# A change to a kernel

A Trainium2 kernel in raw Bass. Each change is traced through the code before it is run; then its result is given, and at the end why.

## The inputs

From the reference program:

~~~python
kernel_name = 'mk_recurrent_d1_jaxref_r8_073b31'
_drawn_inputs = setup_inputs
def setup_inputs(seed: int=0):
    np.random.seed(seed)
    _w = jnp.asarray
    def _L0_attn_setup():
        import jax, jax.numpy as jnp
        import numpy as np
        D_MODEL = 256
        NHEAD = 16
        LN_EPS = 1e-05
        key = jax.random.key(seed)
        ks = jax.random.split(key, 6)
        scale = 1.0 / np.sqrt(D_MODEL)
        return {'x': jax.random.normal(ks[0], (4, 512, D_MODEL), dtype=jnp.float32), 'Wq': jax.random.normal(ks[1], (D_MODEL, D_MODEL), dtype=jnp.float32) * scale, 'Wv': jax.random.normal(ks[2], (D_MODEL, D_MODEL), dtype=jnp.float32) * scale, 'Wg': jax.random.normal(ks[3], (D_MODEL, D_MODEL), dtype=jnp.float32) * scale, 'Wo': jax.random.normal(ks[4], (D_MODEL, D_MODEL), dtype=jnp.float32) * scale, 'beta': jnp.full((NHEAD,), -0.2, dtype=jnp.float32), 'ln_g': jnp.ones((D_MODEL,), dtype=jnp.float32), 'ln_b': jnp.zeros((D_MODEL,), dtype=jnp.float32)}
    _L0_attn_in = _L0_attn_setup()
    def _L0_ffn_setup():
        import jax, jax.numpy as jnp
        import numpy as np
        NUM_EXPERTS = 8
        TOP_K = 2
        key = jax.random.key(seed)
        ks = jax.random.split(key, 5)
        B, L, D, H = (2, 256, 256, 512)
        return {'layer_input': jax.random.normal(ks[0], (B, L, D), jnp.float32), 'router_weight': jax.random.normal(ks[1], (NUM_EXPERTS, D), jnp.float32) * 0.02, 'w_in': jax.random.normal(ks[2], (NUM_EXPERTS, 2 * H, D), jnp.float32) * 0.02, 'w_out': jax.random.normal(ks[3], (NUM_EXPERTS, D, H), jnp.float32) * 0.02, 'bias': jax.random.normal(ks[4], (D,), jnp.float32) * 0.02}
    _L0_ffn_in = _L0_ffn_setup()
    _d = {'L0_attn_x': _L0_attn_in['x'], 'L0_attn_Wq': _L0_attn_in['Wq'], 'L0_attn_Wv': _L0_attn_in['Wv'], 'L0_attn_Wg': _L0_attn_in['Wg'], 'L0_attn_Wo': _L0_attn_in['Wo'], 'L0_attn_beta': _L0_attn_in['beta'], 'L0_attn_ln_g': _L0_attn_in['ln_g'], 'L0_attn_ln_b': _L0_attn_in['ln_b'], 'L0_ffn_router_weight': _L0_ffn_in['router_weight'], 'L0_ffn_w_in': _L0_ffn_in['w_in'], 'L0_ffn_w_out': _L0_ffn_in['w_out'], 'L0_ffn_bias': _L0_ffn_in['bias']}
    _x0 = _d['L0_attn_x']
    _d['L0_attn_x'] = jax.random.normal(jax.random.fold_in(jax.random.key(seed), 1), (8, 512, 256), dtype=_x0.dtype)
    del _x0
    return _d
def setup_inputs(seed=0):
    import zlib
    import numpy as np
    out = dict(_drawn_inputs(seed))
    spreads = {'L0_attn_beta': (-0.20000000298023224, 0.6),
     'L0_attn_ln_g': (1.0, 0.6),
     'L0_attn_ln_b': (0.0, 0.8)}
    factors = {'L0_attn_Wq': 6.976,
     'L0_attn_Wv': 6.883,
     'L0_attn_Wg': 7.312,
     'L0_attn_Wo': 6.877,
     'L0_ffn_router_weight': 8.0,
     'L0_ffn_w_in': 8.0,
     'L0_ffn_w_out': 8.0,
     'L0_ffn_bias': 37.82}
    for name, (base, spread) in spreads.items():
        noise = np.random.default_rng([zlib.crc32(name.encode()), seed]).standard_normal(out[name].shape)
        drawn = base * np.exp(spread * noise) if base else spread * noise
        out[name] = jnp.asarray(drawn.astype(out[name].dtype))
    for name, factor in factors.items():
        out[name] = (out[name] * factor).astype(out[name].dtype)
    return out
~~~

## The kernel

This version passes the check below. Parts that the changes do not touch are left out, as marked.

~~~python
from contextlib import ExitStack
import numpy as np
import concourse.bass as bass
from concourse import mybir
F32, F16, I32 = mybir.dt.float32, mybir.dt.float16, mybir.dt.int32
ALU, ACT, AX = mybir.AluOpType, mybir.ActivationFunctionType, mybir.AxisListType
P = 128
B, S, D = 8, 512, 256
T = B * S
NT = T // P
KD = D // P
TPC = S // P
CH = B
# ... lines 14 to 21 stand in the diff
META = 4
ROW = D + META
EW = KD * 2 * HID + KH * D
EARLY = CH - 2
PIECES = 4
# ... lines 27 to 32 stand in the diff
GROUPS = 2
GT = NT // GROUPS
GC = CH // GROUPS
WSCALE = 16.0
EPS = 1e-5
MASKED = -3.0e38
ROWS_OUT = TOPK * T
NO_ROW = float(ROWS_OUT + 1)
# ... lines 41 to 43 left out
def repeat(eng, peeled, end, stride, body):
    for i in range(0, peeled, stride):
        body(i)
    with eng.Fori(peeled, end - stride + 1, stride) as i:
        body(i)
def build(nc, x, wq, wv, wg, wo, beta, ln_g, ln_b, router, w_exp, bias, out):
    ctx = ExitStack()
    with ctx:
        def sb(name, shape, dt=F32):
            return ctx.enter_context(nc.sbuf_tensor(name, shape, dt))
        def sem(name):
            return ctx.enter_context(nc.semaphore(name))
        slots_dram = nc.dram_tensor("slots_dram", (SLOTS, ROW), F32).ap()
        y_dram = nc.dram_tensor("y_dram", (ROWS_OUT, D), F32).ap()
        w_raw = sb("w_raw", [P, E * EW])
        w_hi = w_raw[:, 0:E * EW // 2].bitcast(F16)
        w_lo = w_raw[:, E * EW // 2:E * EW].bitcast(F16)
        xst = w_raw[:, E * EW - NT * D:E * EW].rearrange("p (t d) -> p t d", d=D)
        rows_raw = sb("rows_raw", [P, NT * ROW])
# ... lines 63 to 66 left out
        WORK = 5 * KD * S + STAGES * PIECE
        work = sb("work", [P, WORK])
        at = [0]
        def part(raw, words):
            at[0] += words
            return raw[:, at[0] - words:at[0]]
        def recurrence_buffers(raw):
            n = KD * S
            return (part(raw, n).rearrange("p (m n) -> p m n", m=KD),
                    part(raw, n).rearrange("p (m n) -> p m n", m=KD),
                    part(raw, n // 2).bitcast(F16).rearrange("p (m n) -> p m n", m=KD),
                    part(raw, n // 2).bitcast(F16).rearrange("p (m n) -> p m n", m=KD))
        z = part(work, KD * S).rearrange("p (j d) -> p j d", d=D)
        gate = part(work, KD * S).rearrange("p (m n) -> p m n", m=KD)
        x_early = work[:, at[0]:WORK].rearrange("p (t d) -> p t d", d=D)
        early_buffers = recurrence_buffers(work)
        wst = part(work, STAGES * PIECE).rearrange("p (s n) -> p s n", s=STAGES)
# ... lines 84 to 102 stand in the diff
                for _ in range(CH)]
        x_late = part(w_raw, (CH - X_EARLY) * TPC * D).rearrange("p (t d) -> p t d", d=D)
        late_buffers = recurrence_buffers(w_raw)
        assert at[0] <= E * EW
        res = [a[:, :, 0, :] for a in y_in]
        def x_of(c):
            return (x_early[:, c * TPC:(c + 1) * TPC, :] if c < X_EARLY else
                    x_late[:, (c - X_EARLY) * TPC:(c - X_EARLY + 1) * TPC, :])
        at[0] = (E - 3) * EW // 2
# ... lines 112 to 123 left out
        blk_s, blk_row_f, blk_e8 = [routing((BLOCKS,), "b") for _ in range(3)]
        tok_row = routing((NT,), "t")
        blk_of = routing((BLOCKS,), "b")
        top, least, pos = [[routing((NT,), "t") for c in range(TOPK)] for _ in range(3)]
        th = routing((NT,), "t")
        not_before = routing((P,), "k", dt=F16, words=P // 2)
        ones16 = routing((P,), "k", dt=F16, words=P // 2)
        n_blk_i = routing((E,), "e", dt=I32)
        n_e, n_blk, blk_end, region, base = [routing((E,), "e") for _ in range(5)]
# ... lines 133 to 139 stand in the diff
        cols = sb("cols", [P, 4, KD])
        neg_half = sb("neg_half", [P, TPC])
        spare = sb("spare", [P, 7])
# ... lines 143 to 152 stand in the diff
        AB = [bankA, bankB]
# ... lines 154 to 161 stand in the diff
        rt_loaded, wat_loaded, cols_loaded, bias_loaded = map(
            sem, ("rt_loaded", "wat_loaded", "cols_loaded", "bias_loaded"))
        wst_loaded = [sem(f"wst_loaded{i}") for i in range(STAGES)]
        consts, pool_step = sem("consts"), sem("pool_step")
        rt_hi, rt_split = sem("rt_hi"), sem("rt_split")
        lam_th, lam_ready, bias_halved = sem("lam_th"), sem("lam_ready"), sem("bias_halved")
        wat_hi_ready, wat_lo_ready = sem("wat_hi_ready"), sem("wat_lo_ready")
        bn_done, x_var, x_rstd, x_norm = map(sem, ("bn_done", "x_var", "x_rstd", "x_norm"))
        xt_ps, xt_hi_ready, xt_lo_ready = map(sem, ("xt_ps", "xt_hi_ready", "xt_lo_ready"))
        logits_done, route_step, chosen_ready, ranks_done = map(
            sem, ("logits_done", "route_step", "chosen_ready", "ranks_done"))
        tops_ready, th_ready, routed = map(sem, ("tops_ready", "th_ready", "routed"))
        blocks_ready, rows_scattered, pads_filled = map(
            sem, ("blocks_ready", "rows_scattered", "pads_filled"))
        v_ps, q_ps, g_ps, yt_ps, zt_ps, o_ps = map(
            sem, ("v_ps", "q_ps", "g_ps", "yt_ps", "zt_ps", "o_ps"))
        states_ready, prod_ready, ybn_done, y_var, y_rstd, z_ready = map(
            sem, ("states_ready", "prod_ready", "ybn_done", "y_var", "y_rstd", "z_ready"))
        w_ready, gate_ready, p_ready, p_hi_ready, p_lo_ready, s_ready = map(
# ... lines 181 to 193 stand in the diff
        stored = sem("stored")
        x_v = x.rearrange("(t p) d -> p t d", p=P)
        out_v = out.rearrange("(t p) d -> p t d", p=P)
        y_v = y_dram.rearrange("(t p c) d -> p t c d", p=P, c=TOPK)
        slots_v = slots_dram.rearrange("(n p) r -> p n r", p=P)
        w_exp_v = w_exp.rearrange("p (n w) -> p n w", w=PIECE)
        block = ctx.enter_context(nc.Block())
        @block.sync
        def _(sp):
            def load_x(g):
                for i in range(2):
                    if not isinstance(g, int) or g >= 2:
                        sp.wait_ge(x_loaded[i], g * 8)
                    sp.dma_start(xst[:, bass.ds(g * TPC + i * TPC, TPC), :],
                                 x_v[:, bass.ds(g * TPC + i * TPC, TPC), :]).then_inc(x_loaded[i], 16)
            repeat(sp, 2, CH, 2, load_x)
            def load_w(c):
                for i in range(PIECES):
                    if not isinstance(c, int) or c * PIECES + i >= STAGES:
                        sp.wait_ge(w_lo_ready, c * PIECES + (i + 1 - STAGES))
                    sp.dma_start(wst[:, i % STAGES, :], w_exp_v[:, bass.ds(c * PIECES + i, 1), :].rearrange(
                        "p a w -> p (a w)")).then_inc(wst_loaded[i % STAGES], 16)
# ... lines 216 to 252 stand in the diff
                if c < X_POOL:
                    sp.wait_ge(pool_added, c + 1)
                else:
                    sp.wait_ge(dve_added, c + 1 - X_POOL)
                sp.dma_start(out_v[:, c * TPC:(c + 1) * TPC, :], res[c]).then_inc(stored, 16)
            sp.wait_ge(stored, 16 * CH)
        @block.gpsimd
        def _(pool):
            n = [0]
            def step(ins):
                n[0] += 1
                ins.then_inc(pool_step, 1)
                pool.wait_ge(pool_step, n[0])
# ... lines 266 to 278 left out
            def rstd(i, var_ready, count, out_ready):
# ... lines 280 to 283 left out
                pool.tensor_tensor(stat[i][:, 2, :], stat[i][:, 2, :], stat[i][:, 1, :],
                                   ALU.mult).then_inc(out_ready, 1)
# ... lines 286 to 303 left out
            def scatter(first, end):
                for a in range(first, end):
                    slot, row = scatters[a]
                    if a % (TOPK * GT) == 0:
                        pool.wait_ge(routed, a // (TOPK * GT) + 1)
                    pool.indirect_dma_start(
                        out=slots_dram, out_offset=bass.IndirectOffsetOnAxis(slot, 0),
                        in_=row, in_offset=None,
                        bounds_check=SLOTS - 1, oob_is_err=False).then_inc(rows_scattered, 16)
            done = SCATTERS_FIRST
            scatter(0, done)
            for c in range(EARLY):
                if c >= 1:
                    pool.wait_ge(z_ready, c)
                rstd(0, y_var, c + 1, y_rstd)
                end = min(done + SCATTERS_EACH, N_SCATTERS)
# ... lines 320 to 366 stand in the diff
                pool.tensor_tensor(res[c], res[c], x_of(c), ALU.add).then_inc(pool_added, 1)
            def sum_y(c):
                pool.wait_ge(y_loaded[c], 16)
                pool.tensor_tensor(res[c], y_in[c][:, :, 0, :], y_in[c][:, :, 1, :], ALU.add)\
                    .then_inc(pool_sum, 1)
            for c in range(EARLY, CH):
                pool.wait_ge(z_ready, c)
                rstd(0, y_var, c + 1, y_rstd)
                if c == EARLY:
# ... lines 376 to 380 left out
        def _(act):
            act.dma_start(rt_st[:, :, :], router).then_inc(rt_loaded, 16)
# ... lines 383 to 390 left out
            act.activation(rt[:, :, 0, :], rt_st[:, :, :], ACT.Copy, scale=WSCALE).then_inc(rt_hi, 1)
            def norm_x(g):
                i = g % AHEAD
                act.wait_ge(x_rstd, g + 1)
                for j in range(g * TPC, (g + 1) * TPC):
                    last = act.activation(rows[:, j, 0:D], xst[:, j, :], ACT.Identity,
                                          bias=stat[i][:, 2, j % TPC:j % TPC + 1],
                                          scale=stat[i][:, 1, j % TPC:j % TPC + 1])
                last.then_inc(x_norm, 1)
            def high_xt(g, i):
                act.wait_ge(xt_ps, g + 1)
                act.activation(xnT[:, g, 0:KD, :], AB[i][:, :, :], ACT.Copy).then_inc(xt_hi_ready, 1)
            def route_gates(g):
                tiles = slice(g * GT, (g + 1) * GT)
                act.wait_ge(tops_ready, g + 1)
                act.activation(th[:, tiles], th[:, tiles], ACT.Tanh, scale=0.5 / WSCALE).then_inc(th_ready, 1)
            norm_x(0)
            act.wait_ge(cols_loaded, 48)
            act.activation(cols[:, 3, :], cols[:, 0, :], ACT.Tanh, scale=0.5).then_inc(lam_th, 1)
# ... lines 410 to 420 left out
            def affine(c, buffers=early_buffers):
                _, w, _, _ = buffers
                act.wait_ge(zt_ps, c)
                if not isinstance(c, int) or c >= 2:
                    act.wait_ge(p_lo_ready, KD * (c - 1))
                for m in range(KD):
                    act.activation(w[:, m, :], bankD[:, m, :], ACT.Identity, bias=cols[:, 2, m:m + 1],
                                   scale=cols[:, 1, m:m + 1]).then_inc(w_ready, 1)
            def split_p(c, buffers=early_buffers):
                _, w, p_hi, _ = buffers
                if not isinstance(c, int) or c >= 2:
                    act.wait_ge(o_ps, c - 1)
                for m in range(KD):
                    act.wait_ge(p_ready, KD * (c - 1) + m + 1)
                    act.activation(p_hi[:, m, :], w[:, m, :], ACT.Copy).then_inc(p_hi_ready, 1)
            def convert_w(c, i):
                act.wait_ge(wst_loaded[i % STAGES], c * (PIECES // STAGES * 16) + (i // STAGES * 16 + 16))
                act.activation(w_hi[:, bass.ds((c * PIECES + i) * PIECE, PIECE)], wst[:, i % STAGES, :],
                               ACT.Copy, scale=WSCALE).then_inc(w_hi_ready, 1)
            def keep_s(c):
                act.wait_ge(o_ps, c)
                act.activation(s_all[:, bass.ds(c * TPC - TPC, TPC), :].rearrange("p t d -> p (t d)"),
                               bankC[:, :, :].rearrange("p a b -> p (a b)"), ACT.Copy,
                               scale=1.0 / WSCALE).then_inc(s_ready, 1)
            def silu_moe(*chunks):
                for c in chunks:
# ... lines 447 to 450 left out
                    act.activation(res[c], res[c], ACT.Silu).then_inc(moe_silu, 1)
            def recur(c, convert=True, between=(), buffers=early_buffers, last_early=False):
# ... lines 453 to 459 left out
                act.activation(gate, bankC[:, :, :], ACT.Silu, scale=1.0 / WSCALE).then_inc(gate_ready, 1)
# ... lines 461 to 469 left out
                for j in range(TPC):
                    last = act.activation(z[:, j, :], bankD[:, j // 2, j % 2 * D:j % 2 * D + D],
                                          ACT.Identity, bias=stat[0][:, 2, j:j + 1],
                                          scale=stat[0][:, 1, j:j + 1])
                last.then_inc(z_ready, 1)
                if later:
                    keep_s(c)
            def high_slots(b, i, first):
                act.wait_ge(slot_t_ps, b + 1)
# ... lines 479 to 509 stand in the diff
            split_p(CH, late_buffers)
            silu_moe(*range(len(SUMS_POOL) + 1, CH))
        @block.vector
        def _(dve):
            n = [0]
# ... lines 515 to 532 left out
            def low_xt(g, i):
                dve.wait_ge(xt_hi_ready, g + 1)
                dve.tensor_tensor(xnT[:, g, KD:2 * KD, :], AB[i][:, :, :], xnT[:, g, 0:KD, :],
                                  ALU.subtract).then_inc(xt_lo_ready, 1)
# ... lines 537 to 539 left out
            dve.scalar_tensor_tensor(rt[:, :, 1, :], rt_st[:, :, :], WSCALE, rt[:, :, 0, :],
                                     ALU.mult, ALU.subtract).then_inc(rt_split, 1)
# ... lines 542 to 546 left out
            def choose(g):
                tiles = slice(g * GT, (g + 1) * GT)
# ... lines 549 to 563 left out
                dve.tensor_tensor(chosen[:, g, :, :].rearrange("p e t -> p t e"), oh[0][:, tiles, :],
                                  oh[1][:, tiles, :], ALU.add).then_inc(chosen_ready, 1)
# ... lines 566 to 574 left out
            def place(g):
                tiles = slice(g * GT, (g + 1) * GT)
# ... lines 577 to 589 left out
                dve.tensor_scalar(rows[:, tiles, D + 2], th[:, tiles], -0.5 / WSCALE, 0.5 / WSCALE,
                                  ALU.mult, ALU.add).then_inc(routed, 1)
                if g == 0:
                    step(dve.tensor_tensor(base[:, :], region[:, :], run[:, 0, :, GT - 1], ALU.add))
            for g in range(CH):
# ... lines 595 to 597 left out
                if g == GC:
                    choose(0)
                    dve.wait_ge(wat_hi_ready, 1)
                    dve.scalar_tensor_tensor(wat_lo[:, :, :, :], wat_st, WSCALE, wat_hi[:, :, :, :],
                                             ALU.mult, ALU.subtract).then_inc(wat_lo_ready, 1)
# ... lines 603 to 606 left out
            def count_blocks():
# ... lines 608 to 612 left out
                step(dve.tensor_tensor_scan(blk_end[:, :], seg[:, 0, 1:E + 1], n_blk[:, :], 0.0,
                                            ALU.mult, ALU.add))
            def list_blocks():
                by_block = [P, BLOCKS, E]
                step(dve.tensor_tensor(blk_le[:, :, :], blk_end[:, :].unsqueeze(1).to_broadcast(by_block),
                                       blk_of[:, :].unsqueeze(2).to_broadcast(by_block), ALU.is_le))
                dve.tensor_tensor(blk_n[:, :, :], blk_le[:, :, :],
                                  n_blk[:, :].unsqueeze(1).to_broadcast(by_block), ALU.mult)
                step(dve.tensor_reduce(blk_e8[:, :], blk_le[:, :, :], AX.X, ALU.add))
                step(dve.tensor_reduce(blk_s[:, :], blk_n[:, :, :], AX.X, ALU.add))
# ... lines 623 to 634 stand in the diff
                states, _, _, _ = buffers
                later = not isinstance(c, int) or c >= 1
                dve.wait_ge(v_ps, c + 1)
                if later:
                    dve.wait_ge(yt_ps, c)
                for m in range(KD):
                    last = dve.tensor_tensor_scan(states[:, m, :], cols[:, 3, m:m + 1].to_broadcast([P, S]),
                                                  bankA[:, m, :], 0.0, ALU.mult, ALU.add)
# ... lines 643 to 648 left out
                dve.scalar_tensor_tensor(states, bankB[:, :, :], 1.0 / WSCALE ** 2, states,
                                         ALU.mult, ALU.mult).then_inc(prod_ready, 1)
# ... lines 651 to 671 left out
                for i in range(PIECES if convert else 0):
                    dve.wait_ge(w_hi_ready, c * PIECES + (i + 1))
                    piece = bass.ds((c * PIECES + i) * PIECE, PIECE)
                    dve.scalar_tensor_tensor(w_lo[:, piece], wst[:, i % STAGES, :], WSCALE, w_hi[:, piece],
                                             ALU.mult, ALU.subtract).then_inc(w_lo_ready, 1)
            def times_gate(c, buffers):
                _, w, p_hi, p_lo = buffers
                for m in range(KD):
# ... lines 680 to 682 left out
                    dve.tensor_tensor(w[:, m, :], w[:, m, :], gate[:, m, :], ALU.mult).then_inc(p_ready, 1)
                for m in range(KD):
                    dve.wait_ge(p_hi_ready, KD * (c - 1) + m + 1)
                    dve.tensor_tensor(p_lo[:, m, :], w[:, m, :], p_hi[:, m, :], ALU.subtract)\
                       .then_inc(p_lo_ready, 1)
            repeat(dve, 2, EARLY, 1, recur)
            dve.wait_ge(rows_scattered, 16 * N_SCATTERS)
            def low_slots(b, i):
# ... lines 691 to 731 stand in the diff
                   .then_inc(moe_sum, 1)
            def finish(c):
                dve.wait_ge(moe_silu, c + 1)
                if c < CH - 1:
                    dve.wait_ge(s_ready, c + 1)
                    dve.tensor_tensor(res[c], res[c], s_all[:, c * TPC:(c + 1) * TPC, :], ALU.mult)\
# ... lines 738 to 743 left out
            def add_x(c):
                dve.wait_ge(gated, c + 1)
                dve.wait_ge(x_early_loaded, 16 * X_EARLY)
                dve.wait_ge(x_late_loaded, 16)
                dve.tensor_tensor(res[c], res[c], x_of(c), ALU.add).then_inc(dve_added, 1)
# ... lines 749 to 764 left out
        def _(pe):
            def three(out_ap, pairs, hi_l, lo_l, hi_r, lo_r):
                todo = [(a(k), b(k)) for k in pairs for a, b in ((hi_l, hi_r), (hi_l, lo_r), (lo_l, hi_r))]
                for n, (lhsT, rhs) in enumerate(todo):
                    last = pe.matmul(out_ap, lhsT, rhs, start=(n == 0), stop=(n == len(todo) - 1))
                return last
# ... lines 771 to 816 left out
            project_half(bankC, 2, 0, 1).then_inc(g_ps, 1)
            for g in range(CH - 3, CH):
                route_x(g).then_inc(logits_done, 1)
            def transpose_z(c, after_blocks=False):
                pe.wait_ge(z_ready, c)
                if after_blocks:
                    pe.wait_ge(slot_lo_ready, BLOCKS)
# ... lines 824 to 828 left out
            def project_out(c, buffers):
                _, _, p_hi, p_lo = buffers
                pe.wait_ge(p_lo_ready, KD * c)
# ... lines 832 to 838 left out
            def recur(c, after_blocks=False, buffers=early_buffers, last=False):
                states, _, _, _ = buffers
# ... lines 841 to 843 left out
                project(bankB, 0, c).then_inc(q_ps, 1)
# ... lines 845 to 848 left out
                if later:
                    project(bankC, 2, c).then_inc(g_ps, 1)
# ... lines 851 to 862 left out
                    pe.wait_ge(gate_ready, c + 1)
                    project_out(c, buffers)
            project(bankA, 1, 0).then_inc(v_ps, 1)
            count_ranks(1)
            repeat(pe, 1, EARLY - 1, 1, recur)
# ... lines 868 to 928 stand in the diff
                recur(c, c == EARLY, late_buffers, c == CH - 1)
            transpose_z(CH)
            project_out(CH, late_buffers)
_OUT_SHAPE = (B, S, D)
def kernel(L0_attn_x, L0_attn_Wq, L0_attn_Wv, L0_attn_Wg, L0_attn_Wo, L0_attn_beta, L0_attn_ln_g,
# ... lines 934 to 961 left out
~~~

## The check

Each version is built for the chip and then run in the instruction-level simulator with its race detector on. The run must end, and the outputs must be finite and agree with the reference within bounds. A version can fail by a data race, a semaphore race, a deadlock, NaN or inf, wrong values, a read of memory that it has not written, or a refusal by the build. The simulator fills memory that was never written with NaN and refuses most reads of bytes that still belong to an earlier tile.

## Change 1, to the kernel above

~~~diff
--- before.py
+++ after.py
@@ -14,8 +14,7 @@
 NH = 16
 E, HID, TOPK = 8, 512, 2
 KH = HID // P
-BLOCK = 256
-SB = BLOCK // P
+BLOCK = P
 BLOCKS = (TOPK * T + E * (BLOCK - 1)) // BLOCK
 REGION = T + BLOCK
 SLOTS = E * REGION + BLOCK
@@ -27,6 +26,8 @@
 PIECE = E * EW // (EARLY * PIECES)
 STAGES = 4
 X_EARLY = 7
+DEEP = 4
+PAIRS = BLOCKS // 2
 AHEAD = 4
 X_POOL = 6
 SUMS_POOL = (1, 2, 3, 4)
@@ -84,19 +85,19 @@
         assert at[0] == WORK and X_EARLY * TPC * D == WORK - 2 * KD * S
         wat_st = work[:, 0:4 * KD * D].rearrange("p (a k d) -> p a k d", a=4, k=KD)
         at[0] = 0
-        slot_in = [part(rows_raw, SB * ROW).rearrange("p (s r) -> p s r", r=ROW) for _ in range(2)]
+        slot_in = part(rows_raw, DEEP * ROW).rearrange("p (s r) -> p s r", r=ROW)
         xT = [part(rows_raw, KD * BLOCK).bitcast(F16).rearrange("p (q n) -> p q n", q=2 * KD)
               for _ in range(2)]
-        sil = [part(rows_raw, 2 * BLOCK).rearrange("p (m n) -> p m n", m=2) for _ in range(2)]
-        g32 = [part(rows_raw, 2 * BLOCK).rearrange("p (m n) -> p m n", m=2) for _ in range(2)]
+        sil = [part(rows_raw, KH * BLOCK).rearrange("p (m n) -> p m n", m=KH) for _ in range(2)]
+        g32 = [part(rows_raw, KH * BLOCK).rearrange("p (m n) -> p m n", m=KH) for _ in range(2)]
         g_hi = [part(rows_raw, KH * BLOCK // 2).bitcast(F16).rearrange("p (m n) -> p m n", m=KH)
                 for _ in range(2)]
         g_lo = [part(rows_raw, KH * BLOCK // 2).bitcast(F16).rearrange("p (m n) -> p m n", m=KH)
                 for _ in range(2)]
-        ys = [part(rows_raw, SB * D).rearrange("p (s d) -> p s d", d=D) for _ in range(2)]
+        ys = part(rows_raw, DEEP * D).rearrange("p (s d) -> p s d", d=D)
         half_bias = part(rows_raw, D)
-        is_first, gate_c, dest_f = [[part(rows_raw, SB) for _ in range(2)] for _ in range(3)]
-        dest = [part(rows_raw, SB).bitcast(I32) for _ in range(2)]
+        is_first, gate_c, dest_f = [[part(rows_raw, 2) for _ in range(2)] for _ in range(3)]
+        dest = [part(rows_raw, 2).bitcast(I32) for _ in range(2)]
         assert at[0] <= NT * ROW
         at[0] = 0
         y_in = [part(w_raw, TPC * TOPK * D).rearrange("p (t c d) -> p t c d", t=TPC, c=TOPK)
@@ -133,7 +134,7 @@
         assert at[0] <= E * EW // 2
         wat_hi = sb("wat_hi", [P, 4, KD, D], F16)
         wat_lo = sb("wat_lo", [P, 4, KD, D], F16)
-        rt_st = sb("rt_st", [P, KD, E])
+        rt_st = work[:, 4 * KD * D:4 * KD * D + KD * E].rearrange("p (k e) -> p k e", k=KD)
         rt = sb("rt", [P, KD, 2, E], F16)
         ident32 = sb("ident32", [P, P])
         fill32 = sb("fill32", [P, ROW])
@@ -143,10 +144,9 @@
         bn = [sb(f"bn{i}", [P, TPC, 6]) for i in range(AHEAD)]
         mv = [sb(f"mv{i}", [P, TPC, 2]) for i in range(AHEAD)]
         stat = [sb(f"stat{i}", [P, 3, TPC]) for i in range(AHEAD)]
-        pad_row = sb("pad_row", [1, E], I32)
         blk_e = sb("blk_e", [P, BLOCKS])
-        blk_off = sb("blk_off", [1, BLOCKS], I32)
-        blk_row = sb("blk_row", [1, BLOCKS], I32)
+        blk_table = sb("blk_table", [65, BLOCKS], I32)
+        blk_off, blk_row, pad_row = blk_table[0:1, :], blk_table[32:33, :], blk_table[64:65, 0:E]
         pos_i = [sb(f"pos_i{c}", [P, NT], I32) for c in range(TOPK)]
         bankA, bankB, bankC, bankD = [
             ctx.enter_context(nc.psum_tensor(f"bank{n}", [P, 2, 512], F32)) for n in "ABCD"]
@@ -154,8 +154,8 @@
         logits_ps = bankD[:, 0, 0:NT * E].rearrange("p (t e) -> p t e", t=NT)
         rank_ps = bankD[:, 1, 0:E * NT].rearrange("p (g e t) -> p g e t", g=GROUPS, e=E)
         total_ps = bankD[:, 1, E * NT:2 * E * NT].rearrange("p (g e t) -> p g e t", g=GROUPS, e=E)
-        slots_ps = [bankD[:, i, :].rearrange("p (k n) -> p k n", k=KD) for i in range(2)]
-        first_slots_ps = bankB[:, 0, :].rearrange("p (k n) -> p k n", k=KD)
+        slots_ps = [bankD[:, i, 0:KD * BLOCK].rearrange("p (k n) -> p k n", k=KD) for i in range(2)]
+        first_slots_ps = bankB[:, 0, 0:KD * BLOCK].rearrange("p (k n) -> p k n", k=KD)
         def slots_ps_of(b, i):
             return first_slots_ps if isinstance(b, int) and b == 0 else slots_ps[i]
         x_loaded = [sem(f"x_loaded{i}") for i in range(2)]
@@ -181,13 +181,13 @@
             sem, ("w_ready", "gate_ready", "p_ready", "p_hi_ready", "p_lo_ready", "s_ready"))
         w_hi_ready, w_lo_ready = sem("w_hi_ready"), sem("w_lo_ready")
         x_early_loaded, x_late_loaded = sem("x_early_loaded"), sem("x_late_loaded")
-        slot_loaded = [sem(f"slot_loaded{i}") for i in range(2)]
+        slot_loaded = [sem(f"slot_loaded{i}") for i in range(DEEP)]
         slot_t_ps, slot_hi_ready, slot_lo_ready, h_ps, y_ps, y_sb = map(
             sem, ("slot_t_ps", "slot_hi_ready", "slot_lo_ready", "h_ps", "y_ps", "y_sb"))
         sil_ready, g_ready, g_hi_ready, g_split = map(
             sem, ("sil_ready", "g_ready", "g_hi_ready", "g_split"))
         meta_ready = sem("meta_ready")
-        y_scattered = [sem(f"y_scattered{i}") for i in range(2)]
+        y_scattered = [sem(f"y_scattered{i}") for i in range(DEEP)]
         y_loaded = [sem(f"y_loaded{c}") for c in range(CH)]
         pool_sum, moe_sum, moe_silu, gated, pool_added, dve_added = map(
             sem, ("pool_sum", "moe_sum", "moe_silu", "gated", "pool_added", "dve_added"))
@@ -216,37 +216,42 @@
             for c in range(3):
                 load_w(c)
             sp.wait_ge(blocks_ready, 1)
-            no_tokens = fill32[:, :].unsqueeze(1).to_broadcast([P, SB, ROW])
-            sp.dma_start(slots_v[:, E * REGION // P:, :], no_tokens).then_inc(pads_filled, 16)
+            sp.dma_start(slots_v[:, E * REGION // P, :], fill32[:, :]).then_inc(pads_filled, 16)
             for e in range(E):
                 row = sp.value_load(pad_row[0:1, e:e + 1], min_val=0, max_val=SLOTS - BLOCK)
-                sp.dma_start(slots_dram[bass.ds(row, BLOCK), :].rearrange("(s p) r -> p s r", p=P),
-                             no_tokens).then_inc(pads_filled, 16)
+                sp.dma_start(slots_dram[bass.ds(row, BLOCK), :], fill32[:, :]).then_inc(pads_filled, 16)
             with sp.Fori(3, EARLY) as c:
                 load_w(c)
             sp.wait_ge(pads_filled, 16 * (E + 1))
             sp.wait_ge(rows_scattered, 16 * N_SCATTERS)
             def load_slots(b, i):
-                if not isinstance(b, int) or b >= 2:
-                    sp.wait_ge(slot_t_ps, b - 1)
-                    sp.wait_ge(meta_ready, b - 1)
                 row = sp.value_load(blk_row[0:1, bass.ds(b, 1)], min_val=0, max_val=E * REGION // P)
-                sp.dma_start(slot_in[i], slots_v[:, bass.ds(row, SB), :]).then_inc(slot_loaded[i], 16)
-            def two(b):
-                load_slots(b, 0)
-                load_slots(b + 1, 1)
-                for c in range(b - 2, min(b, X_EARLY)) if isinstance(b, int) and b >= 2 else ():
-                    if c == 0:
-                        sp.wait_ge(w_lo_ready, EARLY * PIECES)
-                        sp.wait_ge(p_lo_ready, KD * (EARLY - 1))
-                    tiles = slice(c * TPC, (c + 1) * TPC)
-                    sp.dma_start(x_early[:, tiles, :], x_v[:, tiles, :]).then_inc(x_early_loaded, 16)
-            repeat(sp, X_EARLY + 3, BLOCKS - 1, 2, two)
-            load_slots(BLOCKS - 1, (BLOCKS - 1) % 2)
+                sp.dma_start(slot_in[:, i, :], slots_v[:, bass.ds(row, 1), :].rearrange(
+                    "p a r -> p (a r)")).then_inc(slot_loaded[i], 16)
+            def load_pair(b, half, n_blocks=2):
+                if not isinstance(b, int) or b >= DEEP:
+                    sp.wait_ge(slot_t_ps, b - 2)
+                    sp.wait_ge(meta_ready, b - 2)
+                for j in range(n_blocks):
+                    load_slots(b + j, 2 * half + j)
+            load_pair(0, 0)
+            load_pair(2, 1)
+            for b in range(4, 2 * X_EARLY + 4, 2):
+                load_pair(b, b // 2 % 2)
+                c = b // 2 - 2
+                if c == 0:
+                    sp.wait_ge(w_lo_ready, EARLY * PIECES)
+                    sp.wait_ge(p_lo_ready, KD * (EARLY - 1))
+                tiles = slice(c * TPC, (c + 1) * TPC)
+                sp.dma_start(x_early[:, tiles, :], x_v[:, tiles, :]).then_inc(x_early_loaded, 16)
+            with sp.Fori(2 * X_EARLY + 4, BLOCKS - 4, 4) as b:
+                load_pair(b, 1)
+                load_pair(b + 2, 0)
+            load_pair(BLOCKS - 1, PAIRS % 2, 1)
             sp.wait_ge(y_ps, BLOCKS)
             sp.dma_start(x_late, x_v[:, X_EARLY * TPC:, :]).then_inc(x_late_loaded, 16)
-            sp.wait_ge(y_scattered[0], 16 * SB * ((BLOCKS + 1) // 2))
-            sp.wait_ge(y_scattered[1], 16 * SB * (BLOCKS // 2))
+            for i in range(DEEP):
+                sp.wait_ge(y_scattered[i], 16 * ((BLOCKS - i + DEEP - 1) // DEEP))
             for c in range(CH):
                 sp.dma_start(y_in[c], y_v[:, c * TPC:(c + 1) * TPC, :, :]).then_inc(y_loaded[c], 16)
             for c in range(CH):
@@ -320,47 +325,53 @@
                 scatter(done, end)
                 done = end
             n_meta = n[0]
-            def meta(b, i, first):
-                pool.wait_ge(slot_loaded[i], b * 8 + 16 if i == 0 else b * 8 + 8)
-                if not first:
-                    pool.wait_ge(y_sb, b - 1)
-                    pool.wait_ge(y_scattered[i], b * 16 if i == 0 else b * 16 - 16)
-                e_b = blk_e[:, bass.ds(b, 1)].to_broadcast([P, SB])
-                pool.tensor_tensor(is_first[i][:, :], slot_in[i][:, :, D], e_b, ALU.subtract)\
+            def meta(q, half, again, n_blocks=2):
+                b, w = q * 2, n_blocks
+                slots = slice(2 * half, 2 * half + w)
+                for i in range(2 * half, 2 * half + w):
+                    pool.wait_ge(slot_loaded[i], q * 8 + (16 - 16 * half))
+                if again:
+                    pool.wait_ge(y_sb, b - 2)
+                    for i in range(2 * half, 2 * half + 2):
+                        pool.wait_ge(y_scattered[i], q * 8 - 16 * half + 8 * half)
+                pool.tensor_tensor(is_first[half][:, 0:w], slot_in[:, slots, D], blk_e[:, bass.ds(b, w)],
+                                   ALU.subtract).then_inc(pool_step, 1)
+                pool.wait_ge(pool_step, q * 3 + n_meta + 1)
+                pool.tensor_tensor(spare[:, half:half + 1], spare[:, 6:7], spare[:, 6:7], ALU.add)
+                pool.tensor_scalar(is_first[half][:, 0:w], is_first[half][:, 0:w], 0.0, None, ALU.is_equal)\
                     .then_inc(pool_step, 1)
-                pool.wait_ge(pool_step, b * 3 + n_meta + 1)
-                pool.tensor_tensor(spare[:, i:i + 1], spare[:, 6:7], spare[:, 6:7], ALU.add)
-                pool.tensor_scalar(is_first[i][:, :], is_first[i][:, :], 0.0, None, ALU.is_equal)\
-                    .then_inc(pool_step, 1)
-                pool.wait_ge(pool_step, b * 3 + n_meta + 2)
-                pool.tensor_tensor(gate_c[i][:, :], slot_in[i][:, :, D + 1], is_first[i][:, :], ALU.mult)
-                pool.tensor_tensor(dest_f[i][:, :], slot_in[i][:, :, D + 3], is_first[i][:, :], ALU.subtract)\
-                    .then_inc(pool_step, 1)
-                pool.wait_ge(pool_step, b * 3 + n_meta + 3)
-                pool.tensor_tensor(gate_c[i][:, :], gate_c[i][:, :], slot_in[i][:, :, D + 2], ALU.add)
-                pool.tensor_copy(dest[i][:, :], dest_f[i][:, :]).then_inc(meta_ready, 1)
-            def scatter_y(b, i):
-                pool.wait_ge(y_sb, b + 1)
-                pool.wait_ge(meta_ready, b + 1)
-                pool.tensor_tensor(spare[:, 2 + i:3 + i], spare[:, 6:7], spare[:, 6:7], ALU.add)
-                for s in range(SB):
-                    pool.indirect_dma_start(
-                        out=y_dram, out_offset=bass.IndirectOffsetOnAxis(dest[i][:, s:s + 1], 0),
-                        in_=ys[i][:, s, :], in_offset=None,
-                        bounds_check=ROWS_OUT - 1, oob_is_err=False).then_inc(y_scattered[i], 16)
+                pool.wait_ge(pool_step, q * 3 + n_meta + 2)
+                pool.tensor_tensor(gate_c[half][:, 0:w], slot_in[:, slots, D + 1], is_first[half][:, 0:w],
+                                   ALU.mult)
+                pool.tensor_tensor(dest_f[half][:, 0:w], slot_in[:, slots, D + 3], is_first[half][:, 0:w],
+                                   ALU.subtract).then_inc(pool_step, 1)
+                pool.wait_ge(pool_step, q * 3 + n_meta + 3)
+                pool.tensor_tensor(gate_c[half][:, 0:w], gate_c[half][:, 0:w], slot_in[:, slots, D + 2],
+                                   ALU.add)
+                pool.tensor_copy(dest[half][:, 0:w], dest_f[half][:, 0:w]).then_inc(meta_ready, 2)
+            def scatter_y(q, j, half):
+                pool.wait_ge(y_sb, q * 2 + j + 1)
+                pool.wait_ge(meta_ready, q * 2 + 2)
+                pool.tensor_tensor(spare[:, 2 + j:3 + j], spare[:, 6:7], spare[:, 6:7], ALU.add)
+                i = 2 * half + j
+                pool.indirect_dma_start(
+                    out=y_dram, out_offset=bass.IndirectOffsetOnAxis(dest[half][:, j:j + 1], 0),
+                    in_=ys[:, i, :], in_offset=None,
+                    bounds_check=ROWS_OUT - 1, oob_is_err=False).then_inc(y_scattered[i], 16)
+            def scatter_pair(q, half, again=True, next_blocks=2):
+                scatter_y(q, 0, half)
+                meta(q + 1, 1 - half, again, next_blocks)
+                scatter_y(q, 1, half)
             pool.wait_ge(rows_scattered, 16 * N_SCATTERS)
-            meta(0, 0, True)
-            meta(1, 1, True)
-            scatter_y(0, 0)
-            with pool.Fori(2, BLOCKS - 2, 2) as b:
-                meta(b, 0, False)
-                scatter_y(b - 1, 1)
-                meta(b + 1, 1, False)
-                scatter_y(b, 0)
-            meta(BLOCKS - 1, 0, False)
-            scatter_y(BLOCKS - 2, 1)
-            scatter_y(BLOCKS - 1, 0)
-            n[0] += 3 * BLOCKS
+            meta(0, 0, False)
+            scatter_pair(0, 0, False)
+            with pool.Fori(1, PAIRS - 3, 2) as q:
+                scatter_pair(q, 1)
+                scatter_pair(q + 1, 0)
+            scatter_pair(PAIRS - 2, 1)
+            scatter_pair(PAIRS - 1, 0, next_blocks=1)
+            scatter_y(PAIRS, 0, PAIRS % 2)
+            n[0] += 3 * (PAIRS + 1)
             pool.wait_ge(x_early_loaded, 16 * X_EARLY)
             def add_x(c):
                 pool.wait_ge(gated, c + 1)
@@ -479,31 +490,29 @@
                 if not first:
                     act.wait_ge(h_ps, b * 2 - 2)
                 act.activation(xT[i][:, 0:KD, :], slots_ps_of(b, i), ACT.Copy).then_inc(slot_hi_ready, 1)
-            def halves(b, i, before, last=False):
-                for j in range(2):
-                    if j == 1 and not last:
-                        high_slots(b + 1, 1 - i, before == 0)
-                    act.wait_ge(h_ps, b * 2 + j + 1)
-                    if before >= 1:
-                        act.wait_ge(g_ready, b * 2 - 1 + j)
-                    act.activation(sil[j], AB[j][:, :, 0:BLOCK], ACT.Silu,
-                                   scale=1.0 / WSCALE).then_inc(sil_ready, 1)
-                    act.wait_ge(g_ready, b * 2 + j + 1)
-                    if before >= 2:
-                        act.wait_ge(y_ps, b - 1)
-                    act.activation(g_hi[i][:, 2 * j:2 * j + 2, :], g32[j], ACT.Copy)\
-                       .then_inc(g_hi_ready, 1)
+            def hidden_act(b, i, before, last=False):
+                act.wait_ge(h_ps, b * 2 + 1)
+                if before >= 2:
+                    act.wait_ge(g_ready, b - 1)
+                act.activation(sil[i], AB[i][:, 0, :].rearrange("p (m n) -> p m n", m=KH), ACT.Silu,
+                               scale=1.0 / WSCALE).then_inc(sil_ready, 1)
+                if not last:
+                    high_slots(b + 1, 1 - i, before == 0)
+                act.wait_ge(g_ready, b + 1)
+                if before >= 2:
+                    act.wait_ge(y_ps, b - 1)
+                act.activation(g_hi[i], g32[i], ACT.Copy).then_inc(g_hi_ready, 1)
             repeat(act, 1, EARLY - 1, 1, recur)
             recur(EARLY - 1, last_early=True)
             act.dma_start(half_bias, bias).then_inc(bias_loaded, 16)
-            halves(0, 0, 0)
+            hidden_act(0, 0, 0)
             act.wait_ge(bias_loaded, 16)
             act.activation(half_bias, half_bias, ACT.Copy, scale=0.5).then_inc(bias_halved, 1)
-            halves(1, 1, 1)
+            hidden_act(1, 1, 1)
             with act.Fori(2, BLOCKS - 2, 2) as b:
-                halves(b, 0, 2)
-                halves(b + 1, 1, 2)
-            halves(BLOCKS - 1, 0, 2, last=True)
+                hidden_act(b, 0, 2)
+                hidden_act(b + 1, 1, 2)
+            hidden_act(BLOCKS - 1, 0, 2, last=True)
             recur(EARLY, False, (0,), late_buffers)
             recur(CH - 1, False, SUMS_POOL, late_buffers)
             affine(CH, late_buffers)
@@ -623,12 +632,11 @@
                 step(dve.tensor_tensor(blk_row_f[:, :], blk_of[:, :], blk_s[:, :], ALU.subtract))
                 step(dve.scalar_tensor_tensor(blk_row_f[:, :], blk_e8[:, :], float(REGION // BLOCK),
                                               blk_row_f[:, :], ALU.mult, ALU.add))
-                dve.tensor_scalar(blk_row[:, :], blk_row_f[0:1, :], float(SB), float(E * REGION // P),
-                                  ALU.mult, ALU.min)
+                dve.tensor_scalar(blk_row, blk_row_f[32:33, :], float(E * REGION // P), None, ALU.min)
                 step(dve.tensor_single_scalar(blk_e8[:, :], blk_e8[:, :], float(E - 1), ALU.min))
-                dve.tensor_single_scalar(blk_off[:, :], blk_e8[0:1, :], float(EW), ALU.mult)
+                dve.tensor_single_scalar(blk_off, blk_e8[0:1, :], float(EW), ALU.mult)
                 dve.tensor_single_scalar(blk_e[:, :], blk_e8[:, :], -16.0, ALU.add)
-                dve.tensor_tensor(pad_row[:, :], region[0:1, :], n_e[0:1, :], ALU.add)\
+                dve.tensor_tensor(pad_row, region[64:65, :], n_e[64:65, :], ALU.add)\
                    .then_inc(blocks_ready, 1)
             dve.wait_ge(lam_ready, 1)
             def recur(c, convert=True, buffers=early_buffers):
@@ -691,41 +699,42 @@
                 dve.wait_ge(slot_hi_ready, b + 1)
                 dve.tensor_tensor(xT[i][:, KD:2 * KD, :], slots_ps_of(b, i), xT[i][:, 0:KD, :],
                                   ALU.subtract).then_inc(slot_lo_ready, 1)
-            def half(b, i, j):
-                dve.wait_ge(sil_ready, b * 2 + j + 1)
-                dve.scalar_tensor_tensor(g32[j], sil[j], 1.0 / WSCALE, AB[j][:, :, BLOCK:2 * BLOCK],
+            def product(b, i):
+                dve.wait_ge(sil_ready, b + 1)
+                dve.wait_ge(h_ps, b * 2 + 2)
+                dve.scalar_tensor_tensor(g32[i], sil[i], 1.0 / WSCALE,
+                                         AB[i][:, 1, :].rearrange("p (m n) -> p m n", m=KH),
                                          ALU.mult, ALU.mult).then_inc(g_ready, 1)
-                dve.wait_ge(g_hi_ready, b * 2 + j + 1)
-                dve.tensor_tensor(g_lo[i][:, 2 * j:2 * j + 2, :], g32[j], g_hi[i][:, 2 * j:2 * j + 2, :],
-                                  ALU.subtract).then_inc(g_split, 1)
-            def gate_y(b, i, first):
+            def product_low(b, i):
+                dve.wait_ge(g_hi_ready, b + 1)
+                dve.tensor_tensor(g_lo[i], g32[i], g_hi[i], ALU.subtract).then_inc(g_split, 1)
+            def gate_y(b, q, j, first):
                 dve.wait_ge(y_ps, b + 1)
-                dve.wait_ge(meta_ready, b + 1)
+                dve.wait_ge(meta_ready, q * 2 + 2)
                 if not first:
-                    dve.wait_ge(y_scattered[i], b * 16 if i == 0 else b * 16 - 16)
-                for s in range(SB):
-                    last = dve.scalar_tensor_tensor(ys[i][:, s, :], bankC[:, i, s * D:s * D + D],
-                                                    gate_c[i][:, s:s + 1], half_bias,
-                                                    ALU.mult, ALU.add)
-                last.then_inc(y_sb, 1)
-            def halves(b, i, last=False):
-                half(b, i, 0)
+                    dve.wait_ge(y_scattered[j], b * 4 - 4 * j)
+                half = j // 2
+                dve.scalar_tensor_tensor(ys[:, j, :], bankC[:, b % 2 if isinstance(b, int) else j % 2, 0:D],
+                                         gate_c[half][:, j % 2:j % 2 + 1], half_bias,
+                                         ALU.mult, ALU.add).then_inc(y_sb, 1)
+            def one_block(b, i, before=None, last=False):
                 if not last:
                     low_slots(b + 1, 1 - i)
-                half(b, i, 1)
+                product(b, i)
+                if before is not None:
+                    gate_y(*before)
+                product_low(b, i)
             low_slots(0, 0)
-            halves(0, 0)
-            halves(1, 1)
+            one_block(0, 0)
             dve.wait_ge(bias_halved, 1)
-            gate_y(0, 0, True)
-            with dve.Fori(2, BLOCKS - 2, 2) as b:
-                halves(b, 0)
-                gate_y(b - 1, 1, False)
-                halves(b + 1, 1)
-                gate_y(b, 0, False)
-            halves(BLOCKS - 1, 0, True)
-            gate_y(BLOCKS - 2, 1, False)
-            gate_y(BLOCKS - 1, 0, False)
+            for b in range(1, DEEP + 1):
+                one_block(b, b % 2, (b - 1, (b - 1) // 2, b - 1, True))
+            one_block(DEEP + 1, 1, (DEEP, DEEP // 2, 0, False))
+            with dve.Fori(DEEP // 2 + 1, PAIRS - 1, 2) as q:
+                for j in range(DEEP):
+                    one_block(q * 2 + j, j % 2, (q * 2 + (j - 1), q + (j - 1) // 2, (j + 1) % DEEP, False))
+            one_block(BLOCKS - 1, 0, (BLOCKS - 2, PAIRS - 1, (BLOCKS - 2) % DEEP, False), last=True)
+            gate_y(BLOCKS - 1, PAIRS, (BLOCKS - 1) % DEEP, False)
             def sum_y(c):
                 dve.wait_ge(y_loaded[c], 16)
                 dve.tensor_tensor(res[c], y_in[c][:, :, 0, :], y_in[c][:, :, 1, :], ALU.add)\
@@ -868,61 +877,63 @@
             recur(EARLY - 1, last=True)
             def weights_at(b):
                 return pe.value_load(blk_off[0:1, bass.ds(b, 1)], min_val=0, max_val=(E - 1) * EW)
-            def transpose_slots(b, i, first):
-                pe.wait_ge(slot_loaded[i], b * 8 + 16 if i == 0 else b * 8 + 8)
+            def transpose_slots(b, j, loaded, first):
+                i = j % 2
+                pe.wait_ge(slot_loaded[j], loaded)
                 if not first:
                     pe.wait_ge(slot_lo_ready, b - 1)
                 for k in range(KD):
-                    for s in range(SB):
-                        last = pe.transpose(slots_ps_of(b, i)[:, k, s * P:s * P + P],
-                                            slot_in[i][:, s, k * P:k * P + P], ident32[:, :])
+                    last = pe.transpose(slots_ps_of(b, i)[:, k, :], slot_in[:, j, k * P:k * P + P],
+                                        ident32[:, :])
                 last.then_inc(slot_t_ps, 1)
-            def hidden(b, i, j, off, first):
-                if not first:
-                    pe.wait_ge(g_ready, b * 2 - 1 + j)
-                for m in (2 * j, 2 * j + 1):
-                    for half in range(2):
-                        col = half * HID + m * P
-                        last = three(AB[j][:, m % 2, half * BLOCK:half * BLOCK + BLOCK], range(KD),
-                                     lambda k: w_hi[:, bass.ds(off + (k * 2 * HID + col), P)],
-                                     lambda k: w_lo[:, bass.ds(off + (k * 2 * HID + col), P)],
-                                     lambda k: xT[i][:, k, :],
-                                     lambda k: xT[i][:, KD + k, :])
+            def hidden(i, half, off):
+                for m in range(KH):
+                    col = half * HID + m * P
+                    last = three(AB[i][:, half, m * BLOCK:m * BLOCK + BLOCK], range(KD),
+                                 lambda k: w_hi[:, bass.ds(off + (k * 2 * HID + col), P)],
+                                 lambda k: w_lo[:, bass.ds(off + (k * 2 * HID + col), P)],
+                                 lambda k: xT[i][:, k, :],
+                                 lambda k: xT[i][:, KD + k, :])
                 last.then_inc(h_ps, 1)
             def outputs(b, i, off, first):
-                pe.wait_ge(g_split, b * 2 + 2)
+                pe.wait_ge(g_split, b + 1)
                 if first:
                     pe.wait_ge(s_ready, EARLY - 1)
                 else:
                     pe.wait_ge(y_sb, b - 1)
-                for s in range(SB):
-                    last = three(bankC[:, i, s * D:s * D + D], range(KH),
-                                 lambda k: g_hi[i][:, k, s * P:s * P + P],
-                                 lambda k: g_lo[i][:, k, s * P:s * P + P],
-                                 lambda k: w_hi[:, bass.ds(off + (KD * 2 * HID + k * D), D)],
-                                 lambda k: w_lo[:, bass.ds(off + (KD * 2 * HID + k * D), D)])
-                last.then_inc(y_ps, 1)
-            def one_block(b, i, first=False, last=False, second=False):
+                three(bankC[:, i, 0:D], range(KH),
+                      lambda k: g_hi[i][:, k, :],
+                      lambda k: g_lo[i][:, k, :],
+                      lambda k: w_hi[:, bass.ds(off + (KD * 2 * HID + k * D), D)],
+                      lambda k: w_lo[:, bass.ds(off + (KD * 2 * HID + k * D), D)]).then_inc(y_ps, 1)
+            def one_block(b, i, j, loaded, first=False, last=False, second=False):
                 off = weights_at(b)
                 pe.wait_ge(slot_lo_ready, b + 1)
-                hidden(b, i, 0, off, first)
+                if not first and not second:
+                    pe.wait_ge(g_ready, b - 1)
+                hidden(i, 0, off)
                 if first:
                     pe.wait_ge(z_ready, EARLY)
                 if not last:
-                    transpose_slots(b + 1, 1 - i, first)
-                hidden(b, i, 1, off, first)
+                    transpose_slots(b + 1, j, loaded, first)
+                hidden(i, 1, off)
                 if not first:
-                    outputs(b - 1, 1 - i, weights_at(b - 1), second)
-            transpose_slots(0, 0, True)
+                    outputs(b - 1, 1 - i, weights_at(b - 1), second or (isinstance(b, int) and b == 2))
+            def loaded_of(b):
+                return b // DEEP * 16 + 16
+            transpose_slots(0, 0, 16, True)
             pe.wait_ge(w_lo_ready, EARLY * PIECES)
-            one_block(0, 0, first=True)
-            one_block(1, 1, second=True)
-            with pe.Fori(2, BLOCKS - 2, 2) as b:
-                one_block(b, 0)
-                one_block(b + 1, 1)
-            one_block(BLOCKS - 1, 0, last=True)
+            one_block(0, 0, 1, loaded_of(1), first=True)
+            one_block(1, 1, 2, loaded_of(2), second=True)
+            for b in range(2, DEEP + 2):
+                one_block(b, b % 2, (b + 1) % DEEP, loaded_of(b + 1))
+            with pe.Fori(DEEP + 2, BLOCKS - 4, DEEP) as b:
+                for n in range(DEEP):
+                    j = (DEEP + 2 + n + 1) % DEEP
+                    one_block(b + n, n % 2, j, b * 4 + (4 * (n + 1) - 4 * j + 16))
+            one_block(BLOCKS - 1, 0, 0, 0, last=True)
             outputs(BLOCKS - 1, 0, weights_at(BLOCKS - 1), False)
-            pe.wait_ge(g_ready, 2 * BLOCKS)
+            pe.wait_ge(g_ready, BLOCKS)
             pe.wait_ge(y_sb, BLOCKS)
             project(bankA, 1, EARLY).then_inc(v_ps, 1)
             for c in range(EARLY, CH):
~~~

### Trace

1. The diff, hunk by hunk.
 - Constants: `BLOCK` 256 to 128, `SB` gone, `DEEP = 4`, `PAIRS = BLOCKS // 2`.
 - `rows_raw` carving: four `slot_in` and `ys` slots, two of `xT`, `sil`, `g32`, `g_hi`, `g_lo`.
 - `rt_st` moves into `work`. `blk_off`, `blk_row` and `pad_row` become partitions 0, 32 and 64 of `blk_table`.
 - `slots_ps` narrows to 256 columns. `slot_loaded` and `y_scattered` become four semaphores each.
 - sync: pads, pair loads, final scatter waits. gpsimd: `meta` per pair, `scatter_y` per block.
 - scalar: `hidden_act`. vector: table writes, `product`, `gate_y`. tensor: `transpose_slots`, `hidden`, `outputs`.

2. Constants. `BLOCKS` = (8192 + 8·127)//128 = 71, `PAIRS` = 35, `REGION` = 4224, `SLOTS` = 33920, or 265 tiles. Eight experts need at most 71 blocks. `blk_row` is capped at 264, the last tile, which the first pad DMA fills. The tile count is right.

3. Space. `rows_raw` words are 1040+512+1024+1024+512+512+1024+256+12+4 = 5920, below 8320. Separate small tensors were 156·3+32+64 = 564 bytes; now they are 284+284 = 568. Padded to 32 bytes both are 576. The routing area grows (`blk_le` and `blk_n` go from 624 to 1136 words, if both are fp32). Some of its lines are left out, so its assertion cannot be evaluated.

4. Does `rt_st` at `work[2048:2064]` collide? `wat_st` ends at 2048 and `wst` starts at 5120. The overlap is first with `states`. Its writer is the vector scan, behind the `step` waits of `choose(0)` and `place(0)`, which come after the read of `rt_st` for `rt_split` on the same queue; that read consumes `rt`, which the scalar read of `rt_st` produced. The waits on `rt_hi` are in left-out lines; nothing printed contradicts the order.

5. Table operands. `blk_row` is made from `blk_row_f[32:33, :]`, and `pad_row` from `region[64:65, :]` and `n_e[64:65, :]`: same partition in and out, on quadrant starts. The sources feed [P, ...] operations, so every partition has data.

6. Loop trips.
 - sync peels pairs b=0 to 16; `Fori(18, 67, 4)` covers 18 to 68; the last load is block 70, half 1.
 - gpsimd: `Fori(1, 32, 2)` handles pairs 1 to 32, then 33, 34 and block 70 in slot 2.
 - vector: q=3 to 33 gives blocks 6 to 69, then 70. tensor: b=6 to 66 gives 6 to 69, then 70. scalar: 2 to 69, then 70. All agree.

7. Tensor load counts. Block B in slot j waits `4B - 4j + 16`: block 7, j=3 gives 32; block 8, j=0 gives 48; block 70, j=2 gives 288. Each is the full count.

8. PSUM. `hidden(i, half)` fills one bank with four consecutive closed groups, so a later start harms no open sum. Silu reads half 0 of `AB[i]` while half 1 is another bank. Reuse at block b waits `g_ready >= b - 1`, which covers `product(b-2)` and its silu. Block 1 takes bankB after `slot_lo_ready >= 2`, so the first slots have left it. `bankC` reuse waits `y_sb >= b - 1`. No bank conflict appears.

9. SBUF reuse. `xT[i]` waits both halves through `h_ps >= 2b - 2`. `sil[i]` waits `g_ready >= b - 1`. `g_hi[i]` waits `y_ps >= b - 1`, and `g_lo` inherits that through `g_hi_ready`. `ys` slot 0 at b=4 waits 16; slot 2 at b=70 waits 272 = 17·16. All hold.

10. Is there a cycle? Tensor block b needs `low_slots(b)`, which needs silu of b-1 and the transpose of b, both after `hidden(b-1, half 0)`. `gate_y(b-1)` needs `outputs(b-1)`, which needs only `product_low(b-1)` and older gates. Pair q+1's meta needs y_sb 2q+1 and a load gated on pair q-1. No ring forms.

11. Pool counts. `y_scattered` in `meta` is 8q - 8·half: q=2 gives 16, q=3 gives 16, q=35 gives 272, all exact. `pool_step` adds 3 per pair, 36 pairs, matching `3 * (PAIRS + 1)`. `meta_ready` adds 2; the last scatter needs 72 = 36·2.

12. Does `meta` wait for its loads? The line is `q * 8 + (16 - 16 * half)`. Half 0: q=0 gives 16, q=2 gives 32, right. Half 1: q=1 gives 8, q=3 gives 24, q=35 gives 280, while the full counts are 16, 32 and 288. Each is 8 short.

13. Do other waits cover the shortfall? Before `meta(1)` the pool has seen `y_sb >= 1`. `gate_y(0)` follows `low_slots(2)`, so slot 2 is complete. Slot 3 is not covered. By the Trainium skill's DMA page an intermediate count says nothing about which bytes landed, so on the chip this read is exposed. If a load's `then_inc(..., 16)` lands as one step, no value lies between 0 and 16 and the wait of 8 ends exactly at completion. The same holds for 24 between 16 and 32. Only one load per slot is in flight, because the next waits `slot_t_ps`, so no second DMA can fill the count. The outcome depends on whether completion is modelled as one step.

14. Final waits: `(71 - i + 3)//4` gives 18, 18, 18, 17, the true scatters per slot. `x_early` for c=0 starts after `slot_t_ps >= 2`, behind chunk 5's tensor reads, and after `p_lo_ready`.

15. The increment by 2 on `tensor_copy` is unusual, as the Trainium skill's overview speaks of compute increments of 1; it is a smaller doubt about the build. Weighing: the riskiest new access is the pool's read of `slot_in` slot 3 behind `wait_ge(slot_loaded[3], 8)`. In a run that posts the 16 together, that same line closes it. Every other count is exact, so the forecast leans narrowly to a pass, with a data race on that read as the alternative.

Verdict before the run: it passes the check (chance of passing: 57 in 100).

### Result

The version failed with a semaphore race.

~~~text
SemaphoreRace: Pool (I-1041) waits for semaphore $161 slot_loaded3 >= 8, which can be met part-way through SP (I-331) (incremented it to 16): on hardware the wait may pass before all of it has landed.
~~~

## Trying a fix

Step 12 found it. Pool's `slot_loaded3 >= 8` is `meta(1, 1, False)` at i=3: 8 + (16 - 16) = 8, while SP's load completes at 16. Half 1 needs 8q + 8, as half 0 needs 8q + 16, so the constant must be `16 - 8 * half`.

~~~diff
--- before.py
+++ after.py
@@ -330,5 +330,5 @@
                 slots = slice(2 * half, 2 * half + w)
                 for i in range(2 * half, 2 * half + w):
-                    pool.wait_ge(slot_loaded[i], q * 8 + (16 - 16 * half))
+                    pool.wait_ge(slot_loaded[i], q * 8 + (16 - 8 * half))
                 if again:
                     pool.wait_ge(y_sb, b - 2)
~~~

Odd pairs now wait for 16, 32 and finally 288, each the full count of the loads into slots 2 and 3; even pairs are unchanged. The higher counts add no ring, since pair q's load needs only `meta` and transposes through pair q-2. The other printed counts, in `transpose_slots`, `gate_y` and the scatter waits, are whole. What remains is a second fault hidden behind this early stop, perhaps in the left-out lines. Chance of passing: 85 in 100.

The patched version passed the check.

The pass confirms that `(16 - 8 * half)` removes the race and that no second fault shows in this check; the patched version was not run on a chip. It cures the fault and gives up nothing of the change. In the forecast, "finally 288" holds for slot 2 alone: slot 3's last wait is 272. "needs only `meta` and transposes" is false: from pair 3 the loads also queue behind SP's waits on `w_lo_ready` and `p_lo_ready`.

## Why change 1 failed

The deciding rule comes from the message and agrees with the Trainium skill's DMA page: only a full multiple of 16 means that all data has landed. Before the change, `b * 8 + 16 if i == 0 else b * 8 + 8` was such a multiple for every block. On a chip the short wait can pass early, and the Pool could then compute `gate_c` and `dest` from stale rows in slot 3, so a chip can be harmed (not run).

The trace in hindsight. Step 12 computed the fault exactly, and step 13 found that slot 3 had no other cover. Step 13 then went wrong: it supposed that `then_inc(..., 16)` might land "as one step", so that "the wait of 8 ends exactly at completion". Nothing supports that, and the DMA rule cited in the same step speaks against it. That only one load per slot is in flight does not help, since the fill comes from that load's own engines.

Step 10 says that `outputs(b-1)` "needs only `product_low(b-1)` and older gates"; that leaves out queue order, since `one_block(b)` issues it behind both `hidden` calls of block b and the transpose of block b+1. Its finding that no ring forms stands.

Step 15 inherited the error, took the line as closed where the 16 are posted together, and named a data race as the alternative where a wait met part-way through an increment is a semaphore race. Its doubt about `then_inc(meta_ready, 2)` was unfounded for this check: the build accepted it, and the patched version keeps it. The counts recomputed in steps 2, 3, 6, 7, 9, 11 and 14 hold.

To carry over. When DMA waits are rewritten as formulas over a loop index and a buffer half, evaluate each at its first and last trips for every half. A threshold that can be met part-way through a load's increment of 16 is a semaphore race unless that load's completion is already covered, and a multiple of 16 must also be the one that counts the load being read.
